# A change to a kernel

A Trainium2 kernel in raw Bass for eight cores. Each change is traced through the code before it is run; then its result is given, and at the end why.

## The inputs

From the reference program:

~~~python
kernel_name = 'mk_early_fusion_d1_tok_img4096_r4_9874d1'
~~~

The reference program's inputs, by name, type and shape, before any split over the cores:

~~~text
x: float32 [16, 128, 64, 2]
txt: float32 [16, 128, 1024]
L0_tok_log_dt: float32 [128]
L0_tok_B: float32 [128, 64, 2]
L0_tok_inv_A_real: float32 [128, 64]
L0_tok_A_imag: float32 [128, 64]
L0_attn_Win: float32 [128, 1024]
L0_attn_bin: float32 [128]
L0_attn_ln1_w: float32 [4, 128]
L0_attn_ln1_b: float32 [4, 128]
L0_attn_phz_re: float32 [4, 128]
L0_attn_phz_im: float32 [4, 128]
L0_attn_lc_re: float32 [4, 128]
L0_attn_lc_im: float32 [4, 128]
L0_attn_sc_lin: float32 [4, 128]
L0_attn_ln2_w: float32 [4, 128]
L0_attn_ln2_b: float32 [4, 128]
L0_attn_W1: float32 [4, 512, 128]
L0_attn_b1: float32 [4, 512]
L0_attn_W2: float32 [4, 128, 512]
L0_attn_b2: float32 [4, 128]
L0_attn_lnl_w: float32 [128]
L0_attn_lnl_b: float32 [128]
L0_attn_Wout: float32 [1024, 128]
L0_attn_bout: float32 [1024]
L0_ffn_gate_w: float32 [8, 1024]
L0_ffn_base_w: float32 [1024, 1024]
L0_ffn_base_b: float32 [1024]
L0_ffn_lora_A: float32 [8, 16, 1024]
L0_ffn_lora_B: float32 [8, 1024, 16]
~~~

## The kernel

This version passes the check below. Parts that the changes do not touch are left out, as marked.

~~~python
from contextlib import ExitStack
import numpy as np
import concourse.bass as bass
from concourse import mybir
F32 = mybir.dt.float32
F32R = mybir.dt.float32r
U32 = mybir.dt.uint32
ALU = mybir.AluOpType
ACT = mybir.ActivationFunctionType
AX = mybir.AxisListType
P = 128
CORES = 8
ALL_BATCH = 16
BATCH = ALL_BATCH // CORES
SEQ = 256
TOK = 128
VOC = 1024
KC = VOC // P
STATES = 64
DIM = 128
DFF = 512
FC = DFF // P
DEPTH = 4
# ... lines 24 to 26 left out
TILES = 2 * BATCH
# ... lines 28 to 30 left out
H_CHUNK = 32
H_BLOCK = 8
# ... lines 33 to 38 left out
CA = BATCH * KC
# ... lines 40 to 52 left out
AG = ER + EXPERTS
HALF = 512
HALVES = VOC // HALF
WF_BASE, WF_AG = 0, KC * VOC
WF_OUT = WF_AG + KC * AG
# ... lines 58 to 64 stand in the diff
assert BATCH == 2
FIRST_ITEMS = [0, BATCH]
LATE_TEXT, LATE_TOKENS = 1, BATCH + 1
def place(hc, i):
    t = TILE_OF[i]
    return hc[:, t // 2, t % 2]
RING = 2
EARLY, EARLY_LAYERS = 8, 1
def double(eng, step, rot, products, layers, m, end):
# ... lines 74 to 93 left out
def made(n, ring=RING):
    return n + (1 + ring)
def half(h):
    return slice(h * HALF, (h + 1) * HALF)
def half_made(n, h, ring=RING):
    return made(HALVES * n + h, HALVES * ring)
def free(n):
    return n + 1
def both_free(n):
    return HALVES * free(n)
def build(nc, log_dt, tok_a, tok_c, txt, win_n, bin_, vecs, b1, w1_t, w2_n, experts, row_bias, out):
    with ExitStack() as whole:
        def sb(ctx, name, shape, dt=F32):
            return ctx.enter_context(nc.sbuf_tensor(name, shape, dt))
        def psum(ctx, name, shape, dt=F32):
            return ctx.enter_context(nc.psum_tensor(name, shape, dt))
        def sem(ctx, name):
            return ctx.enter_context(nc.semaphore(name))
        hc = sb(whole, "hc", [P, BATCH, SEQ // P, DIM])
        row = sb(whole, "row", [P, TILES, VOC])
        ident = sb(whole, "ident", [P, P])
        center = sb(whole, "center", [P, P])
        center_sc = sb(whole, "center_sc", [P, DEPTH, P])
        minus_half = sb(whole, "minus_half", [P, 4])
        vec = sb(whole, "vec", [P, DEPTH, N_VEC])
        b1_sb = sb(whole, "b1_sb", [P, DEPTH, FC])
        w1 = sb(whole, "w1", [P, DEPTH, DFF])
        bin_row = sb(whole, "bin_row", [P, DIM])
        rot = sb(whole, "rot", [P, 2, DEPTH, SEQ])
        rotation_products = sb(whole, "rotation_products", [P, 4, P])
        rate = sb(whole, "rate", [P, DEPTH])
        kT = sb(whole, "kT", [P, CA, TOK])
# ... lines 126 to 141 stand in the diff
        c_in_sb = sb(ctx, "c_in_sb", [P, 2, TOK, BATCH])
        both = sb(ctx, "both", [P, 2, TOK, BATCH])
        pair = sb(ctx, "pair", [P, 2, TOK])
        g1 = sb(ctx, "g1", [P, TOK, BATCH])
        g2 = sb(ctx, "g2", [P, TOK, BATCH])
        small = sb(ctx, "small", [P, 20, TOK])
        half = sb(ctx, "half", [P, DEPTH])
        ph = sb(ctx, "ph", [P, 5, DEPTH])
# ... lines 150 to 161 left out
        n2 = sb(ctx, "n2", [P, H_CHUNK, NB0])
        x = sb(ctx, "xs", [P, RING_BLOCKS, H_BLOCK, BATCH, NA])
        y = sb(ctx, "ys", [P, RING_BLOCKS, 2, H_BLOCK, NB1, NB0])
# ... lines 165 to 171 stand in the diff
        level_ps = psum(ctx, "level_ps", [P, 2 * 512])
        y_ps = psum(ctx, "y1_ps", [P, 512])
        k_bank = [psum(ctx, f"k_ps{k}", [P, 512]) for k in range(2)]
# ... lines 175 to 178 left out
        w_re = level_ps[:, 0:H_CHUNK * (NA + NB1)].rearrange("p (h j) -> p h j", j=NA + NB1)
        x_ps = level_ps[:, H_CHUNK * (NA + NB1):].rearrange("p (h b a) -> p h b a", h=H_BLOCK, b=BATCH)
        first_ps = level_ps[:, 0:512].rearrange("p (k h b) -> p k h b", k=2, b=BATCH)
# ... lines 182 to 259 left out
        def _(pool):
# ... lines 261 to 294 left out
            def tables(q):
                at = slice(q * H_CHUNK, (q + 1) * H_CHUNK)
# ... lines 297 to 305 left out
            def expand_y(n):
                lo = n % PER_CHUNK * H_BLOCK
                hs = slice(lo, lo + H_BLOCK)
# ... lines 309 to 313 left out
            def expand_x(n):
                lo = n % PER_CHUNK * H_BLOCK
                hs, at = slice(lo, lo + H_BLOCK), slice(n * H_BLOCK, (n + 1) * H_BLOCK)
# ... lines 317 to 361 left out
        def _(dve):
# ... lines 363 to 480 left out
            def row_stats(i):
                for k in range(2):
                    if i < BATCH:
                        dve.wait_ge(text_in[i], 16)
                        of = row[:, TILE_OF[i], k * 512:(k + 1) * 512]
                    else:
                        dve.wait_ge(rows_turned, k + 1)
                        of = rows_bank[k].rearrange("p c l -> p (c l)")
                    dve.bn_stats(stats[:, i, k], of).then_inc(stats_made, 1)
                dve.wait_ge(stats_made, 2 * i + 2)
                dve.bn_aggr(mv[:, i], stats[:, i].rearrange("p a b -> p (a b)")).then_inc(mv_made, 1)
# ... lines 492 to 521 left out
        def _(act):
# ... lines 523 to 554 left out
            def move_tokens(g):
                lo, heads = GROUPS[g]
                at = slice(lo, lo + heads)
# ... lines 558 to 609 left out
        def _(pe):
            def expand(n):
# ... lines 612 to 624 left out
                for h in range(0, H_BLOCK, 2):
                    heads = min(4, H_BLOCK - h)
                    to = k_bank[g % 2][:, (first + h) * BATCH * NA:(first + h + heads) * BATCH * NA]
                    for part in range(2):
                        mm = pe.matmul(to, y[:, r, part, h:h + 2].rearrange("p h b c -> p (h b c)"),
                                       x[:, r, h:h + heads].rearrange("p h b a -> p (h b a)"), start=(part == 0), stop=(part == 1))
                mm.then_inc(k_done, 1)
            def project(i):
# ... lines 633 to 638 left out
                for c in range(KC):
                    rows = xT[:, i, c] if i < BATCH else kT[:, (i - BATCH) * KC + c]
                    mm = pe.matmul(proj_bank[i], rows, winc[:, c], start=(c == 0), stop=(c == KC - 1))
                mm.then_inc(proj_done, 1)
            def center_weights():
                pe.wait_ge(center_made, 1)
                pe.wait_ge(win_centered, 1)
                for k, bank in enumerate(winc_bank):
                    for c in range(4):
                        at = slice((4 * k + c) * P, (4 * k + c + 1) * P)
                        mm = pe.matmul(bank[:, c], win[:, at], center[:], start=True, stop=True)
                    mm.then_inc(winc_done, 1)
            def center_bin():
                pe.wait_ge(xT_moved, 2 * BATCH)
                pe.matmul(bin_ps, bin_sb[:].to_broadcast([P, P]), center[:], start=True, stop=True).then_inc(bin_done, 1)
            def turn_text(k):
                b, part = divmod(k, 2)
# ... lines 656 to 658 left out
                for c in range(4):
                    mm = pe.transpose(text_bank[k][:, c], row[:, 2 * b + 1, (4 * part + c) * P:(4 * part + c + 1) * P], ident[:])
                mm.then_inc(text_turned, 1)
# ... lines 662 to 674 left out
            for k in range(2):
                for c in range(4):
                    mm = pe.transpose(rows_bank[k][:, c], kT[:, 4 * k + c], ident[:])
# ... lines 678 to 684 stand in the diff
        CH = SEQ // P
        UNITS = DEPTH * BATCH
        PIECES = LOADS * SPLITS
        GROUP = 4
        assert PIECES == GROUP * (UNITS - 2)
        squares = [buf(f"squares{n}", [P, CH, P]) for n in (1, 2)]
        var = [buf(f"var{n}", [P, CH]) for n in (1, 2)]
        rstd = [buf(f"l_rstd{n}", [P, CH]) for n in (1, 2)]
        xn = [buf(f"xn{n}", [P, CH, P]) for n in (1, 2)]
        w2c = buf("w2c", [P, DEPTH, FC, DIM])
# ... lines 695 to 720 stand in the diff
        top_at = buf("top_at", [P, EXPERTS], U32)
        top_at_f = buf("top_at_f", [P, 2])
        gap = buf("gap", [P, 1])
        ratio = buf("ratio", [P, 1])
        share = buf("share", [P, 2])
        picked = buf("picked", [P, 2, EXPERTS])
        weight = buf("weight", [P, EXPERTS])
        number = buf("number", [P, EXPERTS])
        low = conv_im[:, 0:ER]
        low_hi = buf("low_hi", [P, P], F32R)
        low_lo = buf("low_lo", [P, P], F32R)
        banks = psum(ctx, "banks", [P, 8, 512])
        pair = lambda b: banks[:, b:b + 2].rearrange("p b v -> p (b v)")
# ... lines 734 to 742 stand in the diff
        r_ps = pair(6)
        late_proj_ps = banks[:, 5, 0:P]
        late_rows_ps = [banks[:, b] for b in (6, 7)]
        weights_ps = [banks[:, 6 + k % 2].rearrange("p (c d) -> p c d", d=DIM) for k in range(1 + DEPTH)]
        def t_ps(k, u):
            if u < UNITS - 1:
                return banks[:, 1 if k else 2, 0:SEQ]
            if k:
                return banks[:, 4, SEQ:2 * SEQ] if u == UNITS - 1 else None
            return banks[:, 2, 0:SEQ] if u == UNITS - 1 else banks[:, 0 if u == UNITS else 3, SEQ:2 * SEQ]
# ... lines 753 to 755 left out
        late_aggregated = sem(ctx, "late_aggregated")
# ... lines 757 to 760 left out
        weights_done = sem(ctx, "weights_done")
        weights_made = sem(ctx, "weights_made")
        centered = [sem(ctx, f"centered{n}") for n in (1, 2)]
        var_made = [sem(ctx, f"lvar_made{n}") for n in (1, 2)]
        rstd_made = [sem(ctx, f"lrstd_made{n}") for n in (1, 2)]
        xn_made = [sem(ctx, f"xn_made{n}") for n in (1, 2)]
        turned = [sem(ctx, f"turned{n}") for n in (1, 2)]
        y_made = sem(ctx, "y_made")
# ... lines 769 to 775 stand in the diff
        s_made = sem(ctx, "s_made")
        load_in = [sem(ctx, f"load_in{r}") for r in range(LOAD_RING)]
        rot_steps = sem(ctx, "rot_steps")
# ... lines 779 to 781 left out
        hi_made = sem(ctx, "hi_made")
        lo_made = sem(ctx, "lo_made")
        lo_dve_made = sem(ctx, "lo_dve_made")
        z_made = sem(ctx, "experts_z_made")
        z_hi_made = sem(ctx, "experts_z_hi_made")
        z_lo_made = sem(ctx, "experts_z_lo_made")
        row_b_made = sem(ctx, "experts_row_b_made")
        y_done = sem(ctx, "experts_y_done")
        h2_made = sem(ctx, "experts_h2_made")
        h2_b_made = sem(ctx, "experts_h2_b_made")
        r_counted = sem(ctx, "experts_r_counted")
# ... lines 793 to 799 stand in the diff
        ag_done = sem(ctx, "experts_ag_done")
        ag_base_done = sem(ctx, "experts_ag_base_done")
        weight_made = sem(ctx, "experts_weight_made")
        ag_half_made = sem(ctx, "experts_ag_half_made")
        ag_added = sem(ctx, "experts_ag_added")
        gate_steps = sem(ctx, "experts_gate_steps")
        ratio_made = sem(ctx, "experts_ratio_made")
        low_made = sem(ctx, "experts_low_made")
        low_turned = sem(ctx, "experts_low_turned")
        low_hi_made = sem(ctx, "experts_low_hi_made")
        low_lo_made = sem(ctx, "experts_low_lo_made")
        r_done = sem(ctx, "experts_r_done")
# ... lines 812 to 818 stand in the diff
        def halves(i):
# ... lines 820 to 828 stand in the diff
                slot(t, t % RING, min(2, TILES - 1 - t))
        def carry(eng):
# ... lines 831 to 848 stand in the diff
                    sp.wait_ge(result_made, half_made(t, h))
                    sp.dma_start(out[t // 2, (t % 2) * P:(t % 2 + 1) * P, half(h)], row[:, t, half(h)]).then_inc(stored, 16)
            sp.wait_ge(stored, 16 * TILES * HALVES)
        @block.gpsimd
        def _(pool):
            pool.iota(number[:], pattern=[[1, EXPERTS]], base=0, channel_multiplier=0,
                      allow_small_or_imprecise_dtypes=True).then_inc(x_constants, 1)
            def row_rstd(k, u):
# ... lines 857 to 859 left out
                pool.tensor_tensor(rstd[k][:], var[k][:], minus_half[:, 0:CH], ALU.pow).then_inc(rstd_made[k], 1)
            def split_low(n):
                raw, at = piece(n)
                pool.wait_ge(hi_made, n + 1)
                pool.tensor_tensor(wf[:, 1, at], raw, wf[:, 0, at].bitcast(F32), ALU.subtract).then_inc(lo_made, 1)
            def late_row_rstd():
                pool.wait_ge(late_ve_made, 1)
                pool.tensor_tensor(late_rstd[:], late_ve[:], minus_half[:, 0:1], ALU.pow).then_inc(late_rstd_made, 1)
            def biased_row(t):
# ... lines 869 to 878 stand in the diff
                    row_part(t + 1)
            pool.memset(eps_part[:], (EPS / DIM) ** 0.5).then_inc(eps_made, 1)
            count = [0]
# ... lines 882 to 886 left out
            late = {0: [(slice(EARLY_LAYERS, DEPTH), EARLY, 16), (slice(EARLY_LAYERS, DEPTH), 16, 32)],
                    1: [(slice(EARLY_LAYERS, DEPTH), 32, 64), (slice(1, 2), 64, SEQ)],
# ... lines 889 to 891 left out
            for i in range(UNITS):
                one, two = halves(i)
# ... lines 894 to 897 left out
                if not first_leads(i):
                    row_rstd(0, one)
                for n, (layers, have, want) in enumerate(late.get(i, [])):
                    double(pool, step, rot, rotation_products, layers, have, want)
                    pool.sem_inc(late_rotations, 1)
                    if i == 0 and n == 0:
                        late_row_rstd()
                if i >= 2:
# ... lines 906 to 919 stand in the diff
            slots(pool, slot)
        @block.vector
        def _(dve):
# ... lines 923 to 928 left out
            def normalize(k, u):
                dve.wait_ge(rstd_made[k], u + 1)
                if u > 0:
                    dve.wait_ge(turned[k], u)
                dve.tensor_tensor(xn[k][:], c_ps[u % BATCH], rstd[k][:].unsqueeze(2).to_broadcast([P, CH, P]), ALU.mult).then_inc(xn_made[k], 1)
            def split_low(n):
                raw, at = piece(n)
                dve.wait_ge(hi_made, n + 1)
                dve.tensor_tensor(wf[:, 1, at], raw, wf[:, 0, at].bitcast(F32), ALU.subtract).then_inc(lo_dve_made, 1)
            def copy_first(u):
                dve.wait_ge(var_made[0], u + 1)
                dve.wait_ge(centered[0], u + 1)
                dve.tensor_copy(hc[:, u % BATCH], c_ps[u % BATCH]).then_inc(copied[0], 1)
            def copy_second(u):
                dve.wait_ge(var_made[1], u + 1)
                dve.wait_ge(centered[1], u + 1)
                if u == 0:
                    dve.wait_ge(weights_made, 1)
                dve.tensor_tensor(hc[:, u % BATCH], c_ps[u % BATCH], b2_row[:, u // BATCH].unsqueeze(1).to_broadcast([P, CH, P]),
                                  ALU.add).then_inc(copied[1], 1)
            def late_row_stats():
                for h in range(HALVES):
                    dve.wait_ge(late_rows_turned, h + 1)
# ... lines 952 to 958 stand in the diff
                dve.wait_ge(late_projected, 1)
                dve.wait_ge(late_rstd_made, 1)
                dve.scalar_tensor_tensor(place(hc, LATE_TOKENS), late_proj_ps, late_rstd[:], bin_row[:], ALU.mult, ALU.add
                                         ).then_inc(late_items_made, 1)
            def gate_pick(t):
                g = t * GATE_STEPS
                dve.wait_ge(ag_done, made(t, 1))
                dve.wait_ge(low_made, free(t))
                dve.tensor_copy(ag[:], ag_ps[:, 1]).then_inc(ag_half_made, 1)
                dve.wait_ge(ag_half_made, t + 1)
                dve.tensor_tensor(ag[:], ag_ps[:, 0], ag[:], ALU.add).then_inc(ag_added, 1)
                dve.wait_ge(ag_added, made(t, 1))
# ... lines 971 to 977 stand in the diff
                dve.wait_ge(gate_steps, g + 4)
                for k in range(2):
                    dve.tensor_scalar(picked[:, k], number[:], top_at_f[:, k:k + 1], None, ALU.is_equal).then_inc(gate_steps, 1)
            def gate_weigh(t):
                g = t * GATE_STEPS
                dve.wait_ge(ratio_made, t + 1)
                dve.tensor_scalar(share[:, 0:1], ratio[:], -1.0, 1.0, ALU.mult, ALU.add).then_inc(gate_steps, 1)
                dve.tensor_scalar(share[:, 1:2], ratio[:], 1.0, None, ALU.add).then_inc(gate_steps, 1)
                dve.wait_ge(gate_steps, g + 7)
                dve.tensor_scalar(weight[:], picked[:, 0], share[:, 0:1], None, ALU.mult).then_inc(gate_steps, 1)
            def low_rank(t):
                g = t * GATE_STEPS
                dve.wait_ge(gate_steps, g + 9)
                dve.scalar_tensor_tensor(weight[:], picked[:, 1], share[:, 1:2], weight[:], ALU.mult, ALU.add).then_inc(weight_made, 1)
                dve.wait_ge(weight_made, t + 1)
                dve.wait_ge(low_turned, t + 1)
                dve.tensor_tensor(low.rearrange("p (e r) -> p e r", e=EXPERTS), ag[:, 0:ER].rearrange("p (e r) -> p e r", e=EXPERTS),
                                  weight[:].unsqueeze(2).to_broadcast([P, EXPERTS, RANK]), ALU.mult).then_inc(low_made, 1)
            def finish(t, p):
# ... lines 997 to 1026 stand in the diff
                    dve.tensor_tensor(x_lo[:, p, half(h)], x_ps[:, half(h)], x_hi[:, p, half(h)].bitcast(F32), ALU.subtract
                                      ).then_inc(x_lo_made, 1)
            def low_low(t):
                dve.wait_ge(low_hi_made, t + 1)
                dve.tensor_tensor(low_lo[:], low_ps, low_hi[:].bitcast(F32), ALU.subtract).then_inc(low_lo_made, 1)
            def slot(t, p, after):
                gate_pick(t)
# ... lines 1034 to 1047 stand in the diff
                double_one(dve, step, rot, rotated, l, SEQ // 4, SEQ)
            for i in range(UNITS):
                one, two = halves(i)
                if first_leads(i):
                    if one >= BATCH:
                        copy_first(one)
                    normalize(0, one)
# ... lines 1055 to 1068 left out
                dve.wait_ge(y_made, one + 1)
                if two is not None:
                    dve.wait_ge(y2_made, two + 1)
                dve.tensor_tensor(turned_y, y.unsqueeze(1).to_broadcast([P, 2, SEQ]), rot[:, :, l], ALU.mult).then_inc(turned_y_made, 1)
                if i == 0:
                    late_row_moments()
                for part in range(2):
                    dve.wait_ge(turned_y_made, one + 1)
                    dve.tensor_tensor_scan(gain[:, part], rate[:, l:l + 1].to_broadcast([P, SEQ]), turned_y[:, part],
# ... lines 1078 to 1091 stand in the diff
            dve.sem_inc(result_made, HALVES * RING)
            dve.wait_ge(x_constants, 1)
# ... lines 1094 to 1106 stand in the diff
            def variance(k, u):
                act.wait_ge(centered[k], u + 1)
                if u > 0:
                    act.wait_ge(rstd_made[k], u)
                for c in range(CH):
                    ins = act.activation(squares[k][:, c], c_ps[u % BATCH][:, c], ACT.Square, scale=DIM ** -0.5,
                                         bias=eps_part[:], accum_out=var[k][:, c:c + 1])
                ins.then_inc(var_made[k], 1)
            def split_high(n):
                load, k = divmod(n, SPLITS)
                raw, at = piece(n)
                if k == 0:
                    act.wait_ge(load_in[load % LOAD_RING], 16 * (load // LOAD_RING + 1))
                act.activation(wf[:, 0, at], raw, ACT.Copy).then_inc(hi_made, 1)
            def move_weights(k):
                act.wait_ge(weights_done, k + 1)
                dst = b2_row[:] if k == 0 else w2c[:, k - 1]
                act.activation(dst, weights_ps[k], ACT.Copy).then_inc(weights_made, 1)
            def scaled_second(u):
# ... lines 1126 to 1129 left out
                act.activation(y2[:], t_ps(1, u), ACT.Identity, bias=vec[:, l, LN2_B:LN2_B + 1],
                               scale=vec[:, l, LN2_W:LN2_W + 1]).then_inc(y2_made, 1)
            def hidden_silu(u):
                l = u // BATCH
                for j in range(FC):
                    act.wait_ge(m_done, FC * u + j + 1)
                    if u > 0:
                        act.wait_ge(centered[0], BATCH + u)
                    act.activation(s[:, j], m_ps[j], ACT.Silu, bias=b1_sb[:, l, j:j + 1]).then_inc(s_made, 1)
            def ahead_z(t):
                u = UNITS + t // 2
                act.wait_ge(turned[0], u + 1)
                act.wait_ge(centered[1], UNITS)
                if t >= RING:
                    act.wait_ge(z_lo_made, t - RING + 1)
                act.activation(z[:, t % RING], t_ps(0, u)[:, (t % 2) * P:(t % 2 + 1) * P], ACT.Identity, bias=vec[:, 0, LNL_B:LNL_B + 1],
                               scale=vec[:, 0, LNL_W:LNL_W + 1]).then_inc(z_made, 1)
            def ahead_z_hi(t):
                act.wait_ge(z_made, t + 1)
                if t >= RING:
                    act.wait_ge(y_done, both_free(t - 1))
                act.activation(z_hi[:, t % RING], z[:, t % RING], ACT.Copy).then_inc(z_hi_made, 1)
            def ahead_x(t, p):
                act.wait_ge(ag_base_done, free(t))
# ... lines 1154 to 1159 stand in the diff
                    ahead_z(3)
                    ahead_z_hi(2)
                act.wait_ge(gate_steps, t * GATE_STEPS + 2)
                act.activation(ratio[:], gap[:], ACT.Tanh, scale=0.5).then_inc(ratio_made, 1)
                act.wait_ge(low_turned, made(t, 1))
                act.wait_ge(r_done, both_free(t))
                act.activation(low_hi[:], low_ps, ACT.Copy).then_inc(low_hi_made, 1)
                if t == 0:
# ... lines 1168 to 1173 stand in the diff
                one, two = halves(i)
                if first_leads(i):
                    variance(0, one)
                if two is not None:
                    variance(1, two)
                if not first_leads(i):
                    variance(0, one)
                if i == 0:
                    for h in range(HALVES):
                        act.wait_ge(late_counted, h + 1)
                        act.activation(row[:, TILE_OF[LATE_TOKENS], half(h)], late_rows_ps[h], ACT.Copy).then_inc(late_rows_moved, 1)
                if 1 <= i <= 2:
# ... lines 1186 to 1198 stand in the diff
                    scaled_second(two)
# ... lines 1200 to 1210 stand in the diff
            ahead_z(0)
            ahead_z_hi(0)
            scaled_second(UNITS - 1)
# ... lines 1214 to 1221 stand in the diff
            def keep_clock(n, bank):
                for _ in range(n):
                    pe.matmul(banks[:, bank, SEQ:SEQ + P], ident[:], ident[:], start=True, stop=True)
            def add_state(b, last):
                return pe.matmul(c_ps[b], ident[:], hc[:, b], start=True, stop=last)
            def first_of(u):
                add_state(u, True).then_inc(centered[0], 1)
            def state_before_mix(u):
                pe.wait_ge(xn_made[0], u + 1)
                if u >= BATCH:
# ... lines 1232 to 1240 stand in the diff
                dst = t_ps(k, u)
                for c in range(CH):
                    mm = pe.transpose(dst[:, c * P:(c + 1) * P], xn[k][:, c], ident[:])
                mm.then_inc(turned[k], 1)
            def center_weights(k):
# ... lines 1246 to 1249 left out
                for c in range(FC):
                    w = vec[:, c, B2:B2 + 1].to_broadcast([P, P]) if k == 0 else w2_raw[:, k - 1, c * P:(c + 1) * P]
                    mm = pe.matmul(weights_ps[k][:, c], w, center[:], start=True, stop=True)
                mm.then_inc(weights_done, 1)
            def hidden(u):
# ... lines 1255 to 1258 left out
                for j in range(FC):
                    if j >= 3:
                        pe.wait_ge(s_made, FC * u + j - 2)
                    pe.matmul(m_ps[j], w1[:, l, j * P:(j + 1) * P], y2[:], start=True, stop=True).then_inc(m_done, 1)
# ... lines 1263 to 1266 left out
            def back(u, js=range(FC)):
                l = u // BATCH
                for j in js:
                    pe.wait_ge(s_made, FC * u + j + 1)
                    for c in range(CH):
                        mm = pe.matmul(c_ps[u % BATCH][:, c], s[:, j, c * P:(c + 1) * P], w2c[:, l, j], start=False,
                                       stop=(j == FC - 1 and c == CH - 1))
                if js[-1] == FC - 1:
                    mm.then_inc(centered[0], 1)
            late_kT = kT[:, KC:2 * KC]
            def late_turn():
                per = KC // HALVES
                for h in range(HALVES):
                    for c in range(per):
                        mm = pe.transpose(late_rows_ps[h][:, c * P:(c + 1) * P], late_kT[:, h * per + c], ident[:])
                    mm.then_inc(late_rows_turned, 1)
            def late_project():
                for c in range(KC):
                    mm = pe.matmul(late_proj_ps, late_kT[:, c], winc[:, c], start=(c == 0), stop=(c == KC - 1))
                mm.then_inc(late_projected, 1)
            def wide(dst, x_hi_c, x_lo_c, at, start, stop, hs=range(HALVES), x_lo_at=None):
                for k, (x, lo) in enumerate(((x_hi_c, False), (x_hi_c, True), (x_lo_c, False))):
                    if k == 2 and x_lo_at is not None:
                        pe.wait_ge(x_lo_made, x_lo_at)
                    for h in hs:
                        w = wf[:, int(lo), at + h * HALF:at + (h + 1) * HALF]
                        mm = pe.matmul(dst[:, half(h)], x, w, start=(start and k == 0), stop=(stop and k == 2))
                return mm
            def output(t):
# ... lines 1296 to 1311 stand in the diff
                for c in range(KC):
                    if c % (KC // HALVES) == 0:
                        pe.wait_ge(x_lo_made, half_made(t, c // (KC // HALVES)))
                    cs = slice(c * P, (c + 1) * P)
                    w = wf[:, :, WF_AG + c * AG:WF_AG + (c + 1) * AG]
                    if c == 0:
                        pe.matmul(ag_ps, x_hi[:, p, cs], w, start=True, stop=False)
                    pe.matmul(ag_ps[:, 0], x_lo[:, p, cs], w[:, 0], start=False, stop=False)
                    if c > 0:
                        mm = pe.matmul(ag_ps, x_hi[:, p, cs], w, start=False, stop=c == KC - 1)
                mm.then_inc(ag_done, 1)
            def base(t, p, chunks, hs=range(HALVES)):
                if chunks[0] == 0:
                    pe.wait_ge(result_made, HALVES * (t + RING))
                    pe.wait_ge(x_hi_made, half_made(t, 0))
                for c in chunks:
                    cs = slice(c * P, (c + 1) * P)
                    mm = wide(r_ps, x_hi[:, p, cs], x_lo[:, p, cs], WF_BASE + c * VOC, c == 0, False, hs,
                              half_made(t, 0) if c == 0 else None)
                    if c == KC - 1 and hs[-1] == HALVES - 1:
                        mm.then_inc(ag_base_done, 1)
            def turn_low(t):
                if t == 0:
                    pe.wait_ge(z_made, TILES)
                pe.wait_ge(low_made, made(t, 1))
                pe.wait_ge(low_lo_made, free(t))
                pe.transpose(low_ps, low, ident[:]).then_inc(low_turned, 1)
            def low_output(t, h):
                pe.wait_ge(low_lo_made, made(t, 1))
                wide(r_ps, low_hi[:], low_lo[:], WF_B, False, True, [h]).then_inc(r_done, 1)
# ... lines 1342 to 1359 left out
            for i in range(UNITS):
                one, two = halves(i)
# ... lines 1362 to 1394 left out
            for n in (ag_done, low_turned):
                pe.sem_inc(n, 1)
            for n in (y_done, x_turned, r_done):
                pe.sem_inc(n, HALVES)
            pe.sem_inc(ag_base_done, RING)
            keep_clock(6, 4)
            turn_normal(0, UNITS)
            turn_normal(1, UNITS - 1)
# ... lines 1403 to 1412 stand in the diff
           L0_attn_sc_lin, L0_attn_ln2_w, L0_attn_ln2_b, L0_attn_W1, L0_attn_b1, L0_attn_W2, L0_attn_b2,
           L0_attn_lnl_w, L0_attn_lnl_b, L0_attn_Wout, L0_attn_bout, L0_ffn_gate_w, L0_ffn_base_w,
           L0_ffn_base_b, L0_ffn_lora_A, L0_ffn_lora_B):
# ... lines 1416 to 1420 left out
    once = [np.broadcast_to(arr(v), (DEPTH, DIM)) for v in (L0_attn_lnl_w, L0_attn_lnl_b)]
# ... lines 1422 to 1441 left out
    for core in range(CORES):
# ... lines 1443 to 1453 left out
~~~

## The check

Each version is built for the chip and then run in the instruction-level simulator with its race detector on. The run must end, and the outputs must be finite and agree with the reference within bounds. A version can fail by a data race, a semaphore race, a deadlock, NaN or inf, wrong values, a read of memory that it has not written, or a refusal by the build. The simulator fills memory that was never written with NaN and refuses most reads of bytes that still belong to an earlier tile.

## Change 1, to the kernel above

~~~diff
--- before.py
+++ after.py
@@ -58,7 +58,7 @@
 WF_B = WF_OUT + VOC
 N_WF = WF_B + VOC
 LOADS, SPLITS = DEPTH * BATCH, 3
-LOAD_RING = 3
+LOAD_RING = 4
 WF_PIECE = N_WF // (LOADS * SPLITS)
 assert WF_PIECE * LOADS * SPLITS == N_WF and WF_PIECE % 2 == 0
 TILE_OF = [2 * b + 1 for b in range(BATCH)] + [2 * b for b in range(BATCH)]
@@ -126,16 +126,17 @@
         winc = sb(whole, "winc", [P, KC, DIM])
         state0 = sb(whole, "state0", [P, 2, DEPTH])
         w2_raw = sb(whole, "w2_raw", [P, DEPTH, DFF])
+        mv = sb(whole, "mv", [P, TILES, 2])
         tokens_and_projection(nc, sb, psum, sem, log_dt, tok_a, tok_c, txt, win_n, bin_, vecs, b1, w1_t, w2_n,
                               hc, row, ident, center, center_sc, minus_half, vec, b1_sb, w1, w2_raw, bin_row, rot, rotation_products,
-                              rate, state0, kT, winc)
+                              rate, state0, kT, winc, mv)
         with ExitStack() as late:
             wf = sb(late, "wf", [P, 2, N_WF], F32R)
             layers_and_experts(nc, sb, psum, sem, experts, row_bias, row, hc, ident, center, center_sc, minus_half, vec, b1_sb,
-                               w1, w2_raw, bin_row, rot, rotation_products, rate, state0, kT, winc, wf, out)
+                               w1, w2_raw, bin_row, rot, rotation_products, rate, state0, kT, winc, mv, wf, out)
 def tokens_and_projection(nc, sb, psum, sem, log_dt, tok_a, tok_c, txt, win_n, bin_, vecs, b1, w1_t, w2_n,
                           hc, row, ident, center, center_sc, minus_half, vec, b1_sb, w1, w2_raw, bin_row, rot, rotation_products,
-                          rate, state0, kT, winc):
+                          rate, state0, kT, winc, mv):
     with ExitStack() as ctx:
         ldt = sb(ctx, "ldt", [P, TOK])
         par = sb(ctx, "par", [P, 4, TOK])
@@ -165,7 +166,6 @@
         win = sb(ctx, "win_sb", [P, VOC])
         xT = sb(ctx, "xT", [P, BATCH, KC, P])
         stats = sb(ctx, "stats", [P, TILES, 2, 6])
-        mv = sb(ctx, "mv", [P, TILES, 2])
         var_eps = sb(ctx, "var_eps", [P, TILES])
         rstd = sb(ctx, "rstd", [P, TILES])
         trig_ps = psum(ctx, "trig_ps", [P, 2 * 512])
@@ -678,7 +678,7 @@
                 mm.then_inc(rows_turned, 1)
             project(BATCH)
 def layers_and_experts(nc, sb, psum, sem, experts, row_bias, row, hc, ident, center, center_sc, minus_half, vec, b1_sb,
-                       w1, w2_raw, bin_row, rot, rotation_products, rate, state0, kT, winc, wf, out):
+                       w1, w2_raw, bin_row, rot, rotation_products, rate, state0, kT, winc, mv, wf, out):
     with ExitStack() as ctx:
         def buf(name, shape, dt=F32):
             return sb(ctx, name, shape, dt)
@@ -695,26 +695,28 @@
         b2_row = buf("b2_row", [P, DEPTH, DIM])
         conv_im = buf("conv_im", [P, SEQ])
         rotated = conv_im[:].rearrange("p (k m) -> p k m", k=2)
-        mix = buf("mix", [P, SEQ])
+        conv_re = buf("conv_re", [P, SEQ])
         warm = buf("layers_warm", [P, 1])
         eps_part = buf("eps_part", [P, 1])
         y2 = buf("y2l", [P, SEQ])
         s = buf("s", [P, FC, SEQ])
-        wf_raw = buf("wf_raw", [P, LOAD_RING, SPLITS, WF_PIECE])
+        wf_raw = buf("wf_raw", [P, LOAD_RING - 1, SPLITS, WF_PIECE])
         bias = kT[:].rearrange("p a h -> p (a h)").rearrange("p (k v) -> p k v", k=2)
         late_stats = buf("late_stats", [P, HALVES, 6])
-        late_mv = buf("late_mv", [P, 2])
+        late_mv = mv[:, LATE_TOKENS]
         late_ve = buf("late_ve", [P, 1])
         late_rstd = buf("late_rstd", [P, 1])
-        z = mix[:].rearrange("p (r c) -> p r c", r=RING)
+        z = conv_re[:].rearrange("p (r c) -> p r c", r=RING)
         ag = buf("ag", [P, AG])
         z_hi = buf("z_hi", [P, RING, P], F32R)
         z_lo = buf("z_lo", [P, RING, P], F32R)
         r_stats = buf("r_stats", [P, HALVES, 6])
         r_mv = buf("r_mv", [P, 2])
         r_ve = buf("r_ve", [P, 1])
-        r_rstd = buf("r_rstd", [P, 1])
-        xhat = winc[:].rearrange("p c d -> p (c d)")
+        r_rstd = buf("r_rstd", [P, TILES])
+        sums = buf("sums", [P, 4])
+        bias_mean, wout_mean = sums[:, 0:1], sums[:, 3:4]
+        level = buf("level", [P, TILES])
         x_hi = buf("x_hi", [P, RING, VOC], F32R)
         x_lo = buf("x_lo", [P, RING, VOC], F32R)
         top = buf("top", [P, EXPERTS])
@@ -734,9 +736,10 @@
         c_ps = [banks[:, b, 0:SEQ].rearrange("p (c d) -> p c d", c=CH) for b in (0, 3)]
         turned_y = banks[:, 1].rearrange("p (k l) -> p k l", k=2)
         gain = banks[:, 2].rearrange("p (k l) -> p k l", k=2)
-        y, conv_re = banks[:, 4, 0:SEQ], banks[:, 4, SEQ:2 * SEQ]
+        y = banks[:, 4, 0:SEQ]
         m_ps = [banks[:, 5 + j % 3, 0:SEQ] for j in range(FC)]
         low_ps = banks[:, 3, 0:P]
+        level_ps = banks[:, 2, 0:1]
         ag_ps = banks[:, 0, 0:2 * AG].rearrange("p (k n) -> p k n", k=2)
         y_ps = pair(1)
         x_ps = pair(4)
@@ -769,7 +772,6 @@
         turned_y_made = sem(ctx, "turned_y_made")
         gain_made = sem(ctx, "gain_made")
         conv_made = sem(ctx, "conv_made")
-        mix_made = sem(ctx, "mix_made")
         copied = [sem(ctx, f"copied{n}") for n in (1, 2)]
         y2_made = sem(ctx, "y2l_made")
         m_done = sem(ctx, "m_done")
@@ -793,7 +795,12 @@
         r_aggregated = sem(ctx, "experts_r_aggregated")
         r_ve_made = sem(ctx, "experts_r_ve_made")
         r_rstd_made = sem(ctx, "experts_r_rstd_made")
-        xhat_made = sem(ctx, "experts_xhat_made")
+        bias_counted = sem(ctx, "bias_counted")
+        wout_counted = sem(ctx, "wout_counted")
+        wout_mean_made = sem(ctx, "wout_mean_made")
+        level_done = sem(ctx, "experts_level_done")
+        level_made = sem(ctx, "experts_level_made")
+        row_level_made = sem(ctx, "experts_row_level_made")
         x_turned = sem(ctx, "experts_turned")
         x_hi_made = sem(ctx, "experts_hi_made")
         x_lo_made = sem(ctx, "experts_lo_made")
@@ -812,7 +819,7 @@
         result_made = sem(ctx, "experts_result_made")
         x_constants = sem(ctx, "experts_constants")
         x_waited = sem(ctx, "experts_waited")
-        bias_in = sem(ctx, "experts_bias_in")
+        bias_in = [sem(ctx, f"experts_bias_in{k}") for k in range(2)]
         stored = sem(ctx, "stored")
         block = ctx.enter_context(nc.Block())
         LATE_NEEDED = [0, 4, 6, 7]
@@ -820,9 +827,13 @@
             return (i if i < UNITS else None), (i - 1 if i > 0 else None)
         def first_leads(i):
             return i % 2 == 0
+        shared = w2_raw[:].rearrange("p l f -> p (l f)")[:, 0:SPLITS * WF_PIECE].rearrange("p (k w) -> p k w", k=SPLITS)
+        def place_of(load):
+            r = load % LOAD_RING
+            return wf_raw[:, r] if r < LOAD_RING - 1 else shared
         def piece(n):
             load, k = divmod(n, SPLITS)
-            return wf_raw[:, load % LOAD_RING, k], slice(n * WF_PIECE, (n + 1) * WF_PIECE)
+            return place_of(load)[:, k], slice(n * WF_PIECE, (n + 1) * WF_PIECE)
         GATE_STEPS = 9
         def slots(eng, slot):
             for t in range(TILES):
@@ -831,18 +842,23 @@
             eng.sem_inc(x_waited, 1)
         @block.sync
         def _(sp):
+            def load_bias(k):
+                sp.dma_start(bias[:, k], row_bias[k:k + 1].to_broadcast([P, VOC])).then_inc(bias_in[k], 16)
             for n in range(LOADS):
-                if n == LOAD_RING:
+                if n == 1:
+                    load_bias(0)
+                if n == LOAD_RING - 1:
+                    sp.wait_ge(weights_done, 1 + DEPTH)
+                if n == LOAD_RING + 1:
                     sp.wait_ge(late_projected, 1)
-                    for k in range(2):
-                        sp.dma_start(bias[:, k], row_bias[k:k + 1].to_broadcast([P, VOC])).then_inc(bias_in, 16)
+                    load_bias(1)
                 if n >= LOAD_RING:
                     done = SPLITS * (n - LOAD_RING + 1)
                     sp.wait_ge(lo_made, done - done // GROUP)
                     if done >= GROUP:
                         sp.wait_ge(lo_dve_made, done // GROUP)
                 at = SPLITS * WF_PIECE
-                sp.dma_start(wf_raw[:, n % LOAD_RING], experts[:, n * at:(n + 1) * at].rearrange("p (k w) -> p k w", k=SPLITS)
+                sp.dma_start(place_of(n), experts[:, n * at:(n + 1) * at].rearrange("p (k w) -> p k w", k=SPLITS)
                              ).then_inc(load_in[n % LOAD_RING], 16)
             for t in range(TILES):
                 for h in range(HALVES):
@@ -869,10 +885,10 @@
                 pool.tensor_tensor(row[:, t], row[:, t], bias[:, 0], ALU.add).then_inc(row_b_made, 1)
             def row_part(t):
                 pool.wait_ge(r_ve_made, t + 1)
-                pool.wait_ge(xhat_made, free(t))
-                carry(pool)
-                pool.tensor_tensor(r_rstd[:], r_ve[:], minus_half[:, 0:1], ALU.pow).then_inc(r_rstd_made, 1)
-                pool.wait_ge(xhat_made, made(t, 1))
+                pool.tensor_tensor(r_rstd[:, t:t + 1], r_ve[:], minus_half[:, 0:1], ALU.pow).then_inc(r_rstd_made, 1)
+                if t == 0:
+                    pool.wait_ge(bias_in[1], 16)
+                pool.wait_ge(row_level_made, t + 1)
                 pool.tensor_tensor(row[:, t], row[:, t], bias[:, 1], ALU.add).then_inc(h2_b_made, 1)
             def slot(t, p, after):
                 if after > 0:
@@ -906,14 +922,13 @@
                     for k in range(GROUP - 1):
                         split_low((i - 2) * GROUP + k)
                 if i > UNITS - TILES:
-                    pool.wait_ge(bias_in, 32)
+                    pool.wait_ge(bias_in[0], 16)
                     biased_row(i - (UNITS - TILES) - 1)
             pool.sem_inc(row_b_made, RING)
             pool.sem_inc(h2_b_made, RING)
-            pool.sem_inc(r_rstd_made, 1)
             row_rstd(0, UNITS)
             row_rstd(1, UNITS - 1)
-            pool.wait_ge(z_lo_made, 1)
+            pool.wait_ge(z_lo_made, 2)
             biased_row(TILES - 1)
             row_part(0)
             row_rstd(0, UNITS + 1)
@@ -952,7 +967,7 @@
                     dve.bn_stats(late_stats[:, h], late_rows_ps[h]).then_inc(late_counted, 1)
             def late_row_moments():
                 dve.wait_ge(late_counted, HALVES)
-                dve.bn_aggr(late_mv[:], late_stats[:].rearrange("p a b -> p (a b)")).then_inc(late_aggregated, 1)
+                dve.bn_aggr(late_mv, late_stats[:].rearrange("p a b -> p (a b)")).then_inc(late_aggregated, 1)
                 dve.wait_ge(late_aggregated, 1)
                 dve.tensor_scalar(late_ve[:], late_mv[:, 1:2], EPS, None, ALU.add).then_inc(late_ve_made, 1)
             def late_tokens():
@@ -971,7 +986,8 @@
                 carry(dve)
                 dve.max(top[:], ag[:, ER:AG]).then_inc(gate_steps, 1)
                 dve.wait_ge(gate_steps, g + 1)
-                dve.tensor_tensor(gap[:], top[:, 1:2], top[:, 0:1], ALU.subtract).then_inc(gate_steps, 1)
+                dve.wait_ge(r_rstd_made, t + 1)
+                dve.scalar_tensor_tensor(gap[:], top[:, 1:2], top[:, 0:1], r_rstd[:, t:t + 1], ALU.subtract, ALU.mult).then_inc(gate_steps, 1)
                 dve.max_index(top_at[:], top[:], ag[:, ER:AG]).then_inc(gate_steps, 1)
                 dve.wait_ge(gate_steps, g + 3)
                 dve.tensor_copy(top_at_f[:], top_at[:, 0:2]).then_inc(gate_steps, 1)
@@ -997,30 +1013,40 @@
                 dve.wait_ge(h2_b_made, made(t))
                 for h in range(HALVES):
                     dve.wait_ge(r_done, half_made(t, h, 1))
-                    dve.tensor_tensor(row[:, t, half(h)], r_ps[:, half(h)], row[:, t, half(h)], ALU.add).then_inc(result_made, 1)
+                    dve.scalar_tensor_tensor(row[:, t, half(h)], r_ps[:, half(h)], r_rstd[:, t:t + 1], row[:, t, half(h)],
+                                             ALU.mult, ALU.add).then_inc(result_made, 1)
             def mixed_low(t):
                 p = t % RING
                 dve.wait_ge(z_hi_made, t + 1)
                 if t >= RING:
                     dve.wait_ge(y_done, both_free(t - 1))
                 dve.tensor_tensor(z_lo[:, p], z[:, p], z_hi[:, p].bitcast(F32), ALU.subtract).then_inc(z_lo_made, 1)
+            def wout_level():
+                dve.wait_ge(wout_counted, 2)
+                dve.tensor_tensor(wout_mean, sums[:, 1:2], sums[:, 2:3], ALU.add).then_inc(wout_mean_made, 1)
+            def row_level(t):
+                dve.wait_ge(level_done, t + 1)
+                if t == 0:
+                    dve.wait_ge(bias_counted, 1)
+                at = TILE_OF.index(t)
+                dve.scalar_tensor_tensor(level[:, t:t + 1], level_ps, bias_mean, mv[:, at, 0:1], ALU.add, ALU.add).then_inc(level_made, 1)
             def residual(t):
                 dve.wait_ge(row_b_made, made(t))
+                dve.wait_ge(level_made, t + 1)
                 for h in range(HALVES):
                     dve.wait_ge(y_done, half_made(t, h, 1))
-                    dve.tensor_tensor(row[:, t, half(h)], y_ps[:, half(h)], row[:, t, half(h)], ALU.add).then_inc(h2_made, 1)
+                    dve.scalar_tensor_tensor(row[:, t, half(h)], y_ps[:, half(h)], level[:, t:t + 1], row[:, t, half(h)],
+                                             ALU.subtract, ALU.add).then_inc(h2_made, 1)
+            def row_stats(t):
+                for h in range(HALVES):
                     dve.wait_ge(h2_made, half_made(t, h, 1))
                     dve.bn_stats(r_stats[:, h], row[:, t, half(h)]).then_inc(r_counted, 1)
                 dve.wait_ge(r_counted, HALVES * (t + 1))
-                dve.wait_ge(r_rstd_made, free(t))
-                carry(dve)
                 dve.bn_aggr(r_mv[:], r_stats[:].rearrange("p a b -> p (a b)")).then_inc(r_aggregated, 1)
                 dve.wait_ge(r_aggregated, t + 1)
+                if t > 0:
+                    dve.wait_ge(r_rstd_made, t)
                 dve.tensor_scalar(r_ve[:], r_mv[:, 1:2], EPS, None, ALU.add).then_inc(r_ve_made, 1)
-            def row_normal(t):
-                dve.wait_ge(r_rstd_made, made(t, 1))
-                dve.wait_ge(x_turned, both_free(t))
-                dve.tensor_scalar(xhat[:], row[:, t], r_mv[:, 0:1], r_rstd[:], ALU.subtract, ALU.mult).then_inc(xhat_made, 1)
             def row_low(t, p):
                 for h in range(HALVES):
                     dve.wait_ge(x_hi_made, half_made(t, h))
@@ -1034,14 +1060,15 @@
                 gate_weigh(t)
                 low_rank(t)
                 if t > 0 and after > 0:
+                    row_level(t + 1)
                     residual(t + 1)
+                    row_stats(t + 1)
                 if t == 0:
                     mixed_low(2)
                 low_low(t)
                 if t == 0:
                     mixed_low(3)
                 if after > 0:
-                    row_normal(t + 1)
                     row_low(t + 1, 1 - p)
                 finish(t, p)
             for l in range(EARLY_LAYERS):
@@ -1078,14 +1105,12 @@
                                            state0[:, part, l:l + 1], ALU.mult, ALU.add).then_inc(gain_made, 1)
                 if i == 0:
                     late_tokens()
-                for part, conv in enumerate((conv_re, conv_im[:])):
+                if one > 0:
+                    dve.wait_ge(centered[1], one)
+                for part, conv in enumerate((conv_re[:], conv_im[:])):
                     dve.wait_ge(gain_made, 2 * one + part + 1)
                     dve.tensor_tensor(conv, gain[:, part], rot[:, part, l], ALU.mult).then_inc(conv_made, 1)
-                if one > 0:
-                    dve.wait_ge(centered[1], one)
-                dve.wait_ge(conv_made, 2 * one + 2)
-                dve.tensor_tensor(mix[:], conv_re, conv_im[:], ALU.add).then_inc(mix_made, 1)
-            for n in (xhat_made, ag_added, low_made, low_lo_made):
+            for n in (ag_added, low_made, low_lo_made):
                 dve.sem_inc(n, 1)
             dve.sem_inc(h2_made, HALVES)
             dve.sem_inc(x_lo_made, HALVES * RING)
@@ -1094,13 +1119,17 @@
             normalize(0, UNITS)
             copy_second(UNITS - 1)
             normalize(1, UNITS - 1)
+            wout_level()
             mixed_low(0)
+            row_level(0)
+            residual(0)
             mixed_low(1)
-            residual(0)
-            row_normal(0)
+            row_stats(0)
             row_low(0, 0)
+            normalize(0, UNITS + 1)
+            row_level(1)
             residual(1)
-            normalize(0, UNITS + 1)
+            row_stats(1)
             slots(dve, slot)
         @block.scalar
         def _(act):
@@ -1154,6 +1183,23 @@
                 for h in range(HALVES):
                     act.wait_ge(x_turned, half_made(t, h, 1))
                     act.activation(x_hi[:, p, half(h)], x_ps[:, half(h)], ACT.Copy).then_inc(x_hi_made, 1)
+            def bias_sum():
+                act.wait_ge(bias_in[0], 16)
+                act.activation(x_hi[:, 0], bias[:, 0], ACT.Copy, scale=1.0 / VOC, accum_out=bias_mean).then_inc(bias_counted, 1)
+            def wout_sum(k):
+                if k == 0:
+                    act.wait_ge(bias_counted, 1)
+                    act.wait_ge(hi_made, PIECES)
+                else:
+                    act.wait_ge(wout_counted, 1)
+                    act.wait_ge(lo_made, PIECES - PIECES // GROUP)
+                    act.wait_ge(lo_dve_made, PIECES // GROUP)
+                act.activation(x_hi[:, 0], wf[:, k, WF_OUT:WF_OUT + VOC].bitcast(F32), ACT.Copy, scale=1.0 / VOC,
+                               accum_out=sums[:, 1 + k:2 + k]).then_inc(wout_counted, 1)
+            def level_back(t):
+                act.wait_ge(x_turned, both_free(t + 1))
+                act.wait_ge(r_counted, HALVES * (t + 1))
+                act.activation(row[:, t], row[:, t], ACT.Identity, bias=level[:, t:t + 1]).then_inc(row_level_made, 1)
             def slot(t, p, after):
                 if t == 0:
                     ahead_z(2)
@@ -1168,6 +1214,7 @@
                     ahead_z_hi(3)
                 if after > 0:
                     ahead_x(t + 1, 1 - p)
+                    level_back(t + 1)
             act.activation(warm[:], ident[:, 0:1], ACT.Silu)
             act.wait_ge(eps_made, 1)
             for i in range(UNITS):
@@ -1186,13 +1233,14 @@
                     move_weights(2 + i)
                 if 0 < i < UNITS - 1:
                     split_high((i - 1) * GROUP)
+                if i == UNITS - 1:
+                    wout_sum(0)
                 if two is not None and not first_leads(i):
                     scaled_second(two)
                 l = one // BATCH
                 act.wait_ge(turned[0], one + 1)
                 if one > 0:
                     act.wait_ge(turned_y_made, one)
-                    act.wait_ge(mix_made, one)
                 act.activation(y, t_ps(0, one), ACT.Silu, bias=vec[:, l, LN1_B:LN1_B + 1],
                                scale=vec[:, l, LN1_W:LN1_W + 1]).then_inc(y_made, 1)
                 if two is not None and first_leads(i):
@@ -1200,11 +1248,13 @@
                 if i == 0:
                     for k in range(3):
                         move_weights(k)
+                    bias_sum()
                 if two is not None:
                     hidden_silu(two)
                 if 0 < i < UNITS - 1:
                     for k in range(1, GROUP):
                         split_high((i - 1) * GROUP + k)
+            wout_sum(1)
             act.sem_inc(x_hi_made, HALVES * RING)
             variance(0, UNITS)
             variance(1, UNITS - 1)
@@ -1214,8 +1264,10 @@
             ahead_z(1)
             ahead_z_hi(1)
             hidden_silu(UNITS - 1)
+            act.wait_ge(wout_counted, 2)
             ahead_x(0, 0)
             variance(0, UNITS + 1)
+            level_back(0)
             slots(act, slot)
         @block.tensor
         def _(pe):
@@ -1232,9 +1284,11 @@
                     pe.wait_ge(copied[0], u - BATCH + 1)
                 add_state(u % BATCH, False)
             def center_mix(u):
-                pe.wait_ge(mix_made, u + 1)
-                for c in range(CH):
-                    mm = pe.matmul(c_ps[u % BATCH][:, c], mix[:, c * P:(c + 1) * P], center_sc[:, u // BATCH], start=False, stop=(c == CH - 1))
+                for part, conv in enumerate((conv_re, conv_im)):
+                    pe.wait_ge(conv_made, 2 * u + part + 1)
+                    for c in range(CH):
+                        mm = pe.matmul(c_ps[u % BATCH][:, c], conv[:, c * P:(c + 1) * P], center_sc[:, u // BATCH], start=False,
+                                       stop=(part == 1 and c == CH - 1))
                 mm.then_inc(centered[1], 1)
             def turn_normal(k, u):
                 pe.wait_ge(xn_made[k], u + 1)
@@ -1296,16 +1350,21 @@
                 if t == 0:
                     pe.wait_ge(lo_made, PIECES - PIECES // GROUP)
                     pe.wait_ge(lo_dve_made, PIECES // GROUP)
+                    pe.wait_ge(wout_mean_made, 1)
+                pe.wait_ge(z_made, t + 1)
+                pe.wait_ge(h2_made, both_free(t))
+                pe.matmul(level_ps, z[:, t % RING], wout_mean, start=True, stop=True).then_inc(level_done, 1)
                 pe.wait_ge(z_lo_made, t + 1)
-                pe.wait_ge(h2_made, both_free(t))
                 for h in range(HALVES):
+                    if h == HALVES - 1:
+                        pe.wait_ge(level_made, t + 1)
                     wide(y_ps, z_hi[:, t % RING], z_lo[:, t % RING], WF_OUT, True, True, [h]).then_inc(y_done, 1)
-            def turn_rows(t):
-                pe.wait_ge(xhat_made, made(t, 1))
+            def turn_rows(t, hs=range(HALVES)):
                 pe.wait_ge(x_lo_made, HALVES * (t + RING))
-                for h in range(HALVES):
+                for h in hs:
+                    pe.wait_ge(h2_made, half_made(t, h, 1))
                     for c in range(h * KC // HALVES, (h + 1) * KC // HALVES):
-                        mm = pe.transpose(x_ps[:, c * P:(c + 1) * P], xhat[:, c * P:(c + 1) * P], ident[:])
+                        mm = pe.transpose(x_ps[:, c * P:(c + 1) * P], row[:, t, c * P:(c + 1) * P], ident[:])
                     mm.then_inc(x_turned, 1)
             def low_and_gate(t, p):
                 pe.wait_ge(ag_added, free(t))
@@ -1403,10 +1462,10 @@
             state_before_back(UNITS - 1)
             output(0)
             hidden(UNITS - 1)
+            turn_rows(0, [0])
             back(UNITS - 1)
+            turn_rows(0, [1])
             output(1)
-            turn_rows(0)
-            keep_clock(2, 6)
             slots(pe, slot)
 def kernel(x, txt, L0_tok_log_dt, L0_tok_B, L0_tok_inv_A_real, L0_tok_A_imag, L0_attn_Win, L0_attn_bin,
            L0_attn_ln1_w, L0_attn_ln1_b, L0_attn_phz_re, L0_attn_phz_im, L0_attn_lc_re, L0_attn_lc_im,
~~~

### Trace

1. Hunks in order.
- LOAD_RING 3→4; `mv` moves to the outer stack and is passed on.
- `mix` becomes SBUF `conv_re`, with `z` viewing it. `wf_raw` keeps three slots. `late_mv` becomes `mv[:, LATE_TOKENS]`, `r_rstd` gets TILES columns, `sums` and `level` are new, and `xhat` goes.
- `conv_re` leaves bank 4; `level_ps` takes bank 2 column 0.
- Semaphores: `mix_made` and `xhat_made` go. `bias_counted`, `wout_counted`, `wout_mean_made`, `level_done`, `level_made` and `row_level_made` arrive; `bias_in` splits in two.
- SP: the fourth load slot is in `w2_raw`, and bias 0 loads early.
- Pool: `row_part` waits for `row_level_made`; the tail waits for `z_lo_made` 2.
- DVE: gap is scaled by rstd; `row_level`, centred `residual`, `row_stats`, scaled `finish`; the conv write moves behind `centered[1]`.
- ACT: `bias_sum`, `wout_sum`, `level_back`.
- PE: two-part `center_mix`, the level matmul, per-half `turn_rows`.

2. Algebra. `level` = z·mean(Wout) + mean(bias 0) + mean(row). `residual` stores y − level + row, the centred row. The base and low products are linear in it, and `finish` multiplies `r_ps` by `r_rstd[:, t:t + 1]`. The row gets its level back in `level_back`, then bias 1 from Pool. Expert order is unchanged by a positive factor, and `gap` gets that factor. The algebra holds.

3. Who writes `mv`? TILE_OF = [1, 3, 0, 2], so tiles 0..3 read items 2, 0, 3, 1. The first phase waits `2 * i + 2`: item 2 needs 6 counts, so items 0, 1 and 2 come first. Item 3 is written by `bn_aggr(late_mv, ...)`, awaited through `late_aggregated`. These are means of the rows before the bias, as the formula wants.

4. Load ring. The gate maximum writes `top` [P, EXPERTS] and `low_ps` has 128 columns, so with 8 experts and ER = 128, AG = 136, N_WF = 11328, WF_PIECE = 472. One load is 1416 columns, and `w2_raw` has 2048. Load 3 waits `weights_done` 5, the last read of `w2_raw`; ACT needs piece 9 at i = 3, while its `move_weights` calls end at i = 2. Load 4 waits lo 3. Load 7 has done = 12, lo 9 and dve 3: pieces 9 to 11 of load 3 are consumed. `load_in[3]` reaches 16, then 32. Closed.

5. Early bias 0 lands in `kT` chunks 0..7. The second phase reads only `late_kT`, chunks 8..15. Bias 1 at n = 5 waits `late_projected`, which follows the late reads on PE. Closed.

6. `conv_re` reuse. DVE waits `centered[1], one` before both conv writes, so PE's read of the previous unit is finished. `center_mix` waits 2u + 1 and 2u + 2. The view `z` is written after `centered[1], UNITS`. ACT lost its `mix_made` wait: bank 4 now holds `y`, guarded by `turned_y_made`. Could ACT read `t_ps(0, u)` in bank 2 while DVE reads `gain` of unit u − 1? The transpose follows `xn_made[0]` from `normalize`, queued after those conv writes; the Trainium skill describes the VectorE queue as strict FIFO.

7. Scratch `x_hi[:, 0]`: `bias_sum`, then `wout_sum(0)` after `bias_counted`, `wout_sum(1)` after count 1, and `ahead_x(0, 0)` after count 2. All high pieces exist at i = 7 (`hi_made` 24). The low sum waits 18 and 6, split by Pool and DVE in iterations whose ACT inputs are already issued. Partition starts agree, and each `scalar_tensor_tensor` takes at most one tensor from PSUM.

8. Bank 2. The level matmul waits `h2_made` both_free(t), so the earlier `y_ps` was read. The second half waits `level_made` t + 1 before writing bank 2 again. The first half is in bank 1 while DVE reads column 0. Closed.

9. Does `ahead_z(2)` or `(3)` overwrite `z` under a level matmul? Only `z_lo_made` is explicit. Both also wait `turned[0]` 10, from the unit 9 transpose. The printed tail does not issue it before `output(1)`, so it belongs to the slots. The skill says matmuls complete in program order, so the z reads are over.

10. `turn_rows(0, [0])` writes bank 4 after `hidden(UNITS - 1)`, whose input `y2` was the last read of that bank. Half 1 goes to bank 5 after `back` waited all `s_made`. Each half waits its own `h2_made`: 3, then 4, with the initial 2. `level_back(0)` waits `x_turned` 4 and `r_counted` 2, so PE and DVE have finished with that row.

11. Prologue cycle? DVE `residual(0)` needs PE `output(0)`, whose second half needs `row_level(0)`, already ahead. Pool `row_part(0)` needs `level_back(0)`; ACT reaches that after `ahead_x(0, 0)` and the unit 9 variance, fed by `back`. Then Pool makes the rstd for `normalize(0, UNITS + 1)`, and DVE issues `row_level(1)`, freeing `output(1)`. No cycle.

12. `r_mv` and `r_ve` lost `free` waits. `row_stats(t)` waits `r_rstd_made, t` before `r_ve`. Before `bn_aggr(1)`, `normalize(0, 9)` waited Pool work issued after `r_ve_made` 1. For t = 2, `gate_pick(1)` waited `r_rstd_made` 2. The removed initial increment matches counts of t + 1.

13. Slots. `output(2)` now waits `level_made` 3, issued by DVE in slot 1 after `gate_pick(1)`, which needs `ag_done` for tile 1. Should PE issue `output(2)` before `low_and_gate(1)`, both engines would stop. PE's slot body is left out, so this order cannot be settled. With `output(2)` in slot 1 after its gate there is no cycle: `low_rank(1)` needs only `low_turned` 2, from tile 0.

14. Weighing. No printed line fails. The riskiest new access is the bank 2 level column, closed by `pe.wait_ge(level_made, t + 1)`; the remaining doubt is that same wait's place in the unseen PE slot, a possible deadlock. The forecast is a pass.

Verdict before the run: it passes the check (chance of passing: 66 in 100).

### Result

The version passed the check. It also gave the right result on a Trainium2 chip.

## Why change 1 passed

A near version failed with a data race:

~~~text
PsumBankConflict: PSUM bank conflict (core 0): Activation READ(banks) and the earlier PE WRITE(banks) both use PSUM bank 5, partitions 0-31, and nothing orders them: the earlier instruction is PE instruction #458 and engine Activation is only synchronized with PE instructions through #450.
Prior Instruction I-2399 :  PE Matmult out=[dt.float32@banks_set+2944:[[4096, 128], [1, 128]]] in=[dt.float32@ident_set:[[128, 128], [1, 128]], dt.float32@row_set+896:[[4096, 128], [1, 128]]] start_tensor_calc=True stop_tensor_calc=True is_transpose=True tile_size=(128, 128) tile_position=(0, 0)  update:S[experts_turned]++1
[cut]
~~~

From that version to this one:

~~~diff
--- before.py
+++ after.py
@@ -1360,7 +1360,7 @@
                         pe.wait_ge(level_made, t + 1)
                     wide(y_ps, z_hi[:, t % RING], z_lo[:, t % RING], WF_OUT, True, True, [h]).then_inc(y_done, 1)
-            def turn_rows(t):
+            def turn_rows(t, hs=range(HALVES)):
                 pe.wait_ge(x_lo_made, HALVES * (t + RING))
-                for h in range(HALVES):
+                for h in hs:
                     pe.wait_ge(h2_made, half_made(t, h, 1))
                     for c in range(h * KC // HALVES, (h + 1) * KC // HALVES):
@@ -1463,6 +1463,7 @@
             output(0)
             hidden(UNITS - 1)
-            turn_rows(0)
+            turn_rows(0, [0])
             back(UNITS - 1)
+            turn_rows(0, [1])
             output(1)
             slots(pe, slot)
~~~

The riskiest place is `turn_rows(0, [1])`. It writes `x_ps[:, half(1)]`, the second bank of `pair(4)`, which is bank 5. `m_ps` uses banks `5 + j % 3`, so `m_ps[3]` of `hidden(UNITS - 1)` is also in bank 5, and ACT reads it in `hidden_silu`.

Inside `hidden`, the last wait (j = 3) is `s_made` FC*u + 1. That covers the read of `m_ps[0]` but not the read of `m_ps[3]`. `back(UNITS - 1)` waits `pe.wait_ge(s_made, FC * u + j + 1)` for every j, so once it has run the Silu of `m_ps[3]` is complete and half 1 may be written.

The near version called `turn_rows(0)` whole before `back`. Its message names a PE transpose to offset 2944 = 5 * 512 + 384, reading row offset 896, which is chunk 7 and the end of half 1. It collides with an Activation read of bank 5, likely `m_ps[3]`; the message does not print that instruction.

Half 0 goes to bank 4, which `m_ps` does not use, so it can stay before `back`.

The rule is the Trainium skill's PSUM page: two engines on one bank and quadrant must be ordered. The message applies it.

The trace in hindsight. Step 10 decided it: it placed half 1 in bank 5 "after `back` waited all `s_made`", which is exactly what the near version lacked. Recounted: `h2_made` 3 then 4, `x_turned` 4, load 7 with 9 and 3, N_WF 11328 and 24 pieces of 472 all agree with the code. Step 9 leaned on PE slot lines left out, and step 13 on the unseen order of `output(2)` and `low_and_gate(1)`; the clean run settles that this order does not deadlock. Step 14 called the bank 2 level column the riskiest access; the near run shows the bank 5 write is at least as delicate.

To carry over. When PE writes are moved earlier into a PSUM pair, check each bank of the pair against the last reader of whatever shared it, and find the wait already executed on PE that covers that particular read rather than an earlier one in the same ring.
